# A change to a kernel

A Trainium2 kernel in raw Bass. Each change is traced through the code before it is run; then its result is given, and at the end why.

## The inputs

From the reference program:

~~~python
kernel_name = 'mk_adj_resnorm_d2_adj_r2_05a495'
~~~

The reference program's inputs, by name, type and shape:

~~~text
x: float32 [64, 128, 128]
adj: float32 [128, 128]
L0_gnn_Wg0: float32 [128, 128]
L0_gnn_bg0: float32 [128]
L0_gnn_Wg1: float32 [128, 128]
L0_gnn_bg1: float32 [128]
L0_gnn_Wih: float32 [4, 512, 128]
L0_gnn_Whh: float32 [4, 512, 128]
L0_gnn_bih: float32 [4, 512]
L0_gnn_bhh: float32 [4, 512]
L1_gnn_W1: float32 [256, 128]
L1_gnn_b1: float32 [256]
L1_gnn_g1: float32 [256]
L1_gnn_be1: float32 [256]
L1_gnn_W2: float32 [128, 256]
L1_gnn_b2: float32 [128]
L1_gnn_g2: float32 [128]
L1_gnn_be2: float32 [128]
~~~

## The kernel

This version passes the check below. Parts that the changes do not touch are left out, as marked.

~~~python
import concourse.bass as bass
from concourse import mybir
from concourse.alu_op_type import AluOpType as ALU
from contextlib import ExitStack
F32 = mybir.dt.float32
F32R = mybir.dt.float32r
ACT = mybir.ActivationFunctionType
AX = mybir.AxisListType
B, T, D = 64, 128, 128
HID = 256
HALVES = HID // D
GATES = 4
I, F, G, O = range(GATES)
SKIPS = 4
NB = 4
COLS = NB * T
SLOTS = 2
CHUNKS = B // NB
EPS = 1e-5
FUNCS = {I: ACT.Sigmoid, F: ACT.Sigmoid, G: ACT.Tanh, O: ACT.Sigmoid}
ROW_BIH, ROW_BHH = 0, SKIPS * GATES
ROW_BG0 = 2 * SKIPS * GATES
# ... lines 23 to 28 left out
NROWS = ROW_BE2 + 1
def lstm_plan(p):
    windows = T // p
    per_chunk = 8 if windows % 16 == 0 else 7
    return per_chunk, windows // (per_chunk * SLOTS)
def gates_of(step):
    return [I, G, O] if step == 0 else [I, G, F, O]
def need(engine, counter, value):
    if not (isinstance(value, int) and value <= 0):
        engine.wait_ge(counter, value)
def at_chunk(j, stage):
    c = j - stage
    return None if isinstance(c, int) and not 0 <= c < CHUNKS else c
def pipelined(engine, lag, unroll, iteration):
    first = -(-(lag + SLOTS) // unroll) * unroll
    for j in range(first):
        iteration(j, j % unroll)
    with engine.Fori(first, CHUNKS - unroll + 1, unroll) as j:
        for n in range(unroll):
            iteration(j + n, n)
    for j in range(CHUNKS, CHUNKS + lag):
        iteration(j, j % unroll)
def build(nc, x, adj, Wg0, bg0, Wg1, bg1, Wih, Whh, bih, bhh, W1, b1, g1, be1, W2, b2, g2, be2, out):
# ... lines 52 to 54 left out
    with kept:
        def sb(name, shape, dt=F32, where=kept):
            return where.enter_context(nc.sbuf_tensor(name, shape, dt))
        def sem(name):
            return kept.enter_context(nc.semaphore(name))
        H_hi = sb("H_hi", [128, T, B], F32R)
        H_lo = sb("H_lo", [128, T, B], F32R)
        ident = sb("ident", [128, 128])
        a_hatT = sb("a_hatT", [128, T])
        w1T = sb("w1T", [128, HALVES, D])
# ... lines 65 to 67 left out
        bank = [kept.enter_context(nc.psum_tensor(f"bank{n}", [128, COLS], F32)) for n in range(8)]
# ... lines 69 to 78 left out
def first_gnn(nc, sb, sem, mem, bank, x_v, adj, Wg0, bg0, Wg1, bg1, Wih, Whh, bih, bhh, W1, b1, g1, be1,
              W2, b2, g2, be2, H_hi, H_lo, ident, a_hatT, w1T, w2T, cols, gate_bias, w_hi, w_lo):
    AGG, H1, Z2, H2, CELL = 0, 1, 2, 3, 5
    P1_GATES = gates_of(0)
    NG = len(P1_GATES)
    def tile(name, shape, dt=F32):
        return sb(name, shape, dt, mem)
    adj_sb = tile("adj_sb", [128, T])
# ... lines 87 to 101 left out
    GROUPS = [(0, 0)] + [(p, k) for p in range(1, SKIPS) for k in range(2)]
    w_nat = [tile(f"w_nat{n}", [128, GATES, D]) for n in range(len(GROUPS))]
    xs = [tile(f"xs{k}", [128, NB, D]) for k in range(SLOTS)]
    agg = tile("agg", [128, COLS])
# ... lines 106 to 129 left out
    agg_made, agg_out = sem("agg_made"), sem("agg_out")
# ... lines 131 to 137 left out
    P_ADJ, P_ROWS, P_W, P_HAT, P_LSTM = 1, 2, 3, 4, 5
    LATE = {CHUNKS + k: (1 + 2 * k, 2 + 2 * k) for k in range(len(GROUPS) // 2)}
    def group_bank(n):
        return agg_bank if n and n % 2 == 0 else spare
    def by_gate(ap):
        return ap.rearrange("p (g d) -> p g d", g=GATES)
    def load_lstm_weights(engine, n):
        p, k = GROUPS[n]
        engine.dma_start(w_nat[n][:, :, :], (Wih, Whh)[k][p].rearrange("(g h) d -> h g d", g=GATES)).then_inc(w_in[n], 16)
    VECTORS = ((ROW_BIH, bih.rearrange("p (g h) -> (p g) h", g=GATES), SKIPS * GATES),
# ... lines 148 to 151 left out
    VECTORS_BY_ACT = 4
    def load_vector(engine, n, counter):
        row, v, size = VECTORS[n]
        engine.dma_start(rows[row:row + size, :], v).then_inc(counter, 16)
    with nc.Block() as block:
        @block.sync
        def _(sp):
            def load_x(k):
                sp.dma_start(xs[k][:, :, :], x_v[:, k * NB:(k + 1) * NB, :]).then_inc(x_in[k], 16)
            sp.dma_start(adj_sb[:, :], adj).then_inc(adj_in, 16)
            load_x(0)
            sp.dma_start(bg1_row[:, :], bg1.rearrange("(o d) -> o d", o=1)).then_inc(wg_in, 16)
            sp.dma_start(wg0[:, :], Wg0).then_inc(wg_in, 16)
            sp.dma_start(wg1[:, :], Wg1).then_inc(wg_in, 16)
            load_x(1)
            load_lstm_weights(sp, 0)
            with sp.Fori(SLOTS, CHUNKS - SLOTS + 1, SLOTS) as c:
                for k in range(SLOTS):
                    sp.wait_ge(agg_made, c + (k - SLOTS + 1))
                    sp.dma_start(xs[k][:, :, :], x_v[:, bass.ds((c + k) * NB, NB), :]).then_inc(x_in[k], 16)
        @block.gpsimd
        def _(pool):
            nc.gpsimd.memset(ident[:, :], 0.0).then_inc(ident_zero, 1)
            nc.gpsimd.memset(ones[:, :], 1.0).then_inc(ones_made, 1)
            pool.wait_ge(ident_zero, 1)
            nc.gpsimd.affine_select(out=ident[:, :], in_=ident[:, :], compare_op=ALU.not_equal, fill=1.0, base=0,
                                    pattern=[[-1, 128]], channel_multiplier=1).then_inc(ident_made, 1)
            for n in range(VECTORS_BY_ACT, len(VECTORS)):
                load_vector(pool, n, rows_by_pool)
            pool.dma_start(w1_nat[:, :, :], W1.rearrange("(n h) d -> h n d", n=HALVES)).then_inc(small_in, 16)
            pool.dma_start(w2_nat[:, :, :], W2.rearrange("o (n h) -> o n h", n=HALVES)).then_inc(small_in, 16)
            for n in range(1, len(GROUPS)):
                load_lstm_weights(pool, n)
        @block.tensor
        def _(pe):
            def weight_group(n):
                pe.wait_ge(w_in[n], 16)
                need(pe, prep_lo, n - 1)
                for g in range(GATES):
                    last = nc.tensor.transpose(group_bank(n)[:, g * D:(g + 1) * D], w_nat[n][:, g, :], ident[:, :])
                last.then_inc(prep_made, 1)
            def early(j):
                if j == 0:
                    pe.wait_ge(rows_by_act, 16 * VECTORS_BY_ACT)
                    pe.wait_ge(rows_by_pool, 16 * (len(VECTORS) - VECTORS_BY_ACT))
                    nc.tensor.transpose(bank[1][:, 0:NROWS], rows[:, :], ident[0:NROWS, 0:NROWS])
                    pe.wait_ge(act_prep, 1)
                    nc.tensor.matmul(bank[1][:, 128:256], ones[:, :], adjT[:, :], start=True, stop=True).then_inc(prep_made, 1)
                if j == 1:
                    pe.wait_ge(small_in, 32)
# ... lines 202 to 206 left out
                    pe.wait_ge(dve_prep, 7)
                    nc.tensor.transpose(bank[3][:, 0:T], a_half[:, :], ident[:, :]).then_inc(prep_made, 1)
                if j == 2:
                    weight_group(0)
# ... lines 211 to 218 left out
            pe.wait_ge(ones_made, 1)
            nc.tensor.matmul(bank[0][:, 128:256], ones[0:1, :], bg1_row[:, :], start=True, stop=True).then_inc(prep_made, 1)
            pe.wait_ge(act_prep, 1)
            def iteration(j, n):
                c, k = at_chunk(j, CELL), (n - CELL) % SLOTS
                if c is not None:
                    need(pe, gates_out, c * NG)
                    pe.wait_ge(h2_lo_out, c + 1)
                    for g in P1_GATES:
                        ps = gate_bank[g][:, :]
                        nc.tensor.matmul(ps, w_hi[0][0][:, g, :], h2_hi[k][:, :], start=True, stop=False)
                        nc.tensor.matmul(ps, w_hi[0][0][:, g, :], h2_lo[k][:, :], start=False, stop=False)
                        nc.tensor.matmul(ps, w_lo[0][0][:, g, :], h2_hi[k][:, :], start=False, stop=True).then_inc(gates_made, 1)
                c = at_chunk(j, H2)
                if c is not None:
# ... lines 234 to 245 left out
                if c is not None:
                    pe.wait_ge(agg_out, c + 1)
                    nc.tensor.matmul(h1_bank[:, :], wg0[:, :], agg[:, :], start=True, stop=True).then_inc(pre1_made, 1)
                c = at_chunk(j, AGG)
                if c is not None:
                    pe.wait_ge(x_in[n % SLOTS], (c - n % SLOTS) * (16 // SLOTS) + 16)
                    for b in range(NB):
                        last = nc.tensor.matmul(agg_bank[:, b * T:(b + 1) * T], xs[n % SLOTS][:, b, :], adjT[:, :], start=True, stop=True)
                    last.then_inc(agg_made, 1)
                if isinstance(j, int):
                    early(j)
# ... lines 257 to 260 left out
        def _(act):
            for n in range(VECTORS_BY_ACT):
                load_vector(act, n, rows_by_act)
            def weight_group(n):
                p, k = GROUPS[n]
                act.wait_ge(prep_made, P_LSTM + n)
                nc.scalar.copy(w_hi[p][k][:, :, :], by_gate(group_bank(n)[:, :])).then_inc(prep_hi, 1)
            def early(j):
                if j == 0:
                    act.wait_ge(dve_prep, 5)
                    nc.scalar.activation(degs[:, 6:7], degs[:, 4:5], ACT.Sqrt).then_inc(root_out, 1)
                if j == 1:
                    act.wait_ge(prep_made, P_W)
                    nc.scalar.copy(w1T[:, :, :], bank[2][:, 0:2 * D].rearrange("p (n d) -> p n d", n=HALVES))
                    nc.scalar.copy(w2T[:, :, :], bank[2][:, 2 * D:4 * D].rearrange("p (n d) -> p n d", n=HALVES)).then_inc(act_prep, 1)
                if j == 2:
                    weight_group(0)
            act.wait_ge(prep_made, P_ADJ)
            nc.scalar.copy(adjT[:, :], bank[0][:, 0:T]).then_inc(act_prep, 1)
            nc.scalar.copy(bg1_all[:, 0, :], bank[0][:, 128:256])
            nc.scalar.copy(a_normT[:, :], bank[0][:, 256:384]).then_inc(act_prep, 1)
            def iteration(j, n):
                lstm = at_chunk(j, CELL)
                if lstm is not None:
                    need(act, state_made, lstm)
                    for k, g in enumerate(P1_GATES):
                        act.wait_ge(gates_made, lstm * NG + (k + 1))
                        nc.scalar.activation(gate[g][:, :], gate_bank[g][:, :], FUNCS[g],
                                             bias=gate_bias[:, g:g + 1]).then_inc(gates_out, 1)
                c, k = at_chunk(j, H2), (n - H2) % SLOTS
                if c is not None:
                    act.wait_ge(h2_made, c + 1)
                    nc.scalar.activation(h2_hi[k][:, :], h2_bank[:, :], ACT.Relu).then_inc(h2_hi_out, 1)
                c = at_chunk(j, H1)
                if c is not None:
                    act.wait_ge(pre1_out, c + 1)
                    nc.scalar.activation(h1[:, :, :], pre1[:, :, :], ACT.Relu).then_inc(h1_out, 1)
                if lstm is not None:
                    act.wait_ge(cell_made, lstm + 1)
                    nc.scalar.activation(cell_tanh[:, :], cell[:, :], ACT.Tanh).then_inc(tanh_out, 1)
                c = at_chunk(j, AGG)
                if c is not None:
                    act.wait_ge(agg_made, c + 1)
                    nc.scalar.copy(agg[:, :], agg_bank[:, :]).then_inc(agg_out, 1)
                if isinstance(j, int):
                    early(j)
                    for n in LATE.get(j, ()):
                        weight_group(n)
            pipelined(act, CELL, SLOTS, iteration)
        @block.vector
        def _(dve):
            done = [0]
            def step(ins):
                done[0] += 1
                ins.then_inc(dve_prep, 1)
                dve.wait_ge(dve_prep, done[0])
            def weight_group(n):
                p, k = GROUPS[n]
                dve.wait_ge(prep_hi, n + 1)
                nc.vector.tensor_tensor(w_lo[p][k][:, :, :], by_gate(group_bank(n)[:, :]), w_hi[p][k][:, :, :].bitcast(F32),
                                        ALU.subtract).then_inc(prep_lo, 1)
            def early(j):
                if j == 0:
# ... lines 324 to 329 left out
                    nc.vector.tensor_scalar(agg_bias[:, 0, :], bank[1][:, 128:256], cols[:, ROW_BG0:ROW_BG0 + 1], None,
                                            ALU.mult).then_inc(bias_made, 1)
                    dve.wait_ge(bias_made, 1)
                if j == 1:
# ... lines 334 to 347 left out
            def iteration(j, n):
                lstm = at_chunk(j, CELL)
                if lstm is not None:
                    dve.wait_ge(gates_out, lstm * NG + 2)
                    nc.vector.tensor_tensor(cell[:, :], gate[I][:, :], gate[G][:, :], ALU.mult).then_inc(cell_made, 1)
                c = at_chunk(j, H1)
                if c is not None:
                    dve.wait_ge(pre1_made, c + 1)
                    need(dve, h1_out, c)
                    nc.vector.tensor_tensor(pre1[:, :, :], h1_bank[:, :].rearrange("p (b t) -> p b t", b=NB),
                                            agg_bias[:, :, :].to_broadcast([128, NB, T]), ALU.add).then_inc(pre1_out, 1)
                c = at_chunk(j, Z2)
                if c is not None:
                    dve.wait_ge(z2_made, c + 1)
                    nc.vector.tensor_tensor(z2[:, :, :], z2_bank[:, :].rearrange("p (b t) -> p b t", b=NB),
                                            bg1_all[:, :, :].to_broadcast([128, NB, D]), ALU.add).then_inc(z2_out, 1)
                c, k = at_chunk(j, H2), (n - H2) % SLOTS
                if c is not None:
                    dve.wait_ge(h2_hi_out, c + 1)
                    nc.vector.scalar_tensor_tensor(out=h2_lo[k][:, :], in0=h2_bank[:, :], scalar=0.0, in1=h2_hi[k][:, :].bitcast(F32),
                                                   op0=ALU.max, op1=ALU.subtract).then_inc(h2_lo_out, 1)
                if lstm is not None:
                    dve.wait_ge(gates_out, lstm * NG + 3)
                    dve.wait_ge(tanh_out, lstm + 1)
                    nc.vector.tensor_tensor(state[:, :], gate[O][:, :], cell_tanh[:, :], ALU.mult).then_inc(state_made, 1)
                if lstm is not None:
                    here = bass.ds(lstm * NB, NB)
                    by_time = state[:, :].rearrange("p (b t) -> p t b", b=NB)
                    dve.wait_ge(state_made, lstm + 1)
                    nc.vector.tensor_copy(H_hi[:, :, here], by_time).then_inc(state_hi_out, 1)
                    dve.wait_ge(state_hi_out, lstm + 1)
                    nc.vector.tensor_tensor(H_lo[:, :, here], by_time, H_hi[:, :, here].bitcast(F32), ALU.subtract)
# ... lines 380 to 384 left out
def lstms(nc, sb, sem, mem, bank, H_hi, H_lo, gate_bias, w_hi, w_lo):
# ... lines 386 to 400 left out
    START = GATES
# ... lines 402 to 408 left out
    def positions(buf, i, p, per_chunk, x, step):
        first = i * (SLOTS * per_chunk) + x * per_chunk
        grouped = buf[:, 0:T // p * p, :].rearrange("d (w s) b -> d w s b", s=p)
        return grouped[:, bass.ds(first, per_chunk), step, :]
    def earlier(i, p):
        covered, read = (SLOTS * lstm_plan(q)[0] * q for q in (p - 1, p))
        return i * (read // covered) + -(-read // covered)
    with nc.Block() as block:
        @block.gpsimd
        def _(pool):
            for counters in (gates_made, gates_out, cell_made, tanh_out, state_out, forgot, split):
                for x in range(SLOTS):
                    pool.sem_inc(counters[x], START)
        @block.tensor
        def _(pe):
            for p, per_chunk, iters, at, per in plan:
                n = per_chunk * B
                with pe.Fori(0, iters) as i:
                    if p > 2:
                        _, _, _, at0, per0 = plan[p - 3]
                        for y in range(SLOTS):
                            pe.wait_ge(state_out[y], earlier(i, p) * per0["steps"] + at0["steps"])
                    gate_no = 0
                    for step in range(p):
                        gates = gates_of(step)
                        before = gates_of(step - 1 if step > 0 else p - 1)
                        for x in range(SLOTS):
                            in_hi = positions(H_hi, i, p, per_chunk, x, step)
                            in_lo = positions(H_lo, i, p, per_chunk, x, step)
                            for g in gates:
                                ps = bank[x * GATES + g][:, 0:n]
                                if g in before:
                                    pe.wait_ge(gates_out[x], i * per["gates"] + (
                                        at["gates"] + gate_no - len(before) + before.index(g) + 1))
                                nc.tensor.matmul(ps, w_hi[p - 1][0][:, g, :], in_hi, start=True, stop=False)
                                nc.tensor.matmul(ps, w_hi[p - 1][0][:, g, :], in_lo, start=False, stop=False)
                                last = nc.tensor.matmul(ps, w_lo[p - 1][0][:, g, :], in_hi, start=False, stop=step == 0)
                                if step == 0:
                                    last.then_inc(gates_made[x], 1)
                        if step > 0:
                            for x in range(SLOTS):
                                pe.wait_ge(state_out[x], i * per["steps"] + (at["steps"] + step))
                                for g in gates:
                                    ps = bank[x * GATES + g][:, 0:n]
                                    nc.tensor.matmul(ps, w_hi[p - 1][1][:, g, :], state_hi[x][:, 0:n], start=False, stop=False)
                                    nc.tensor.matmul(ps, w_hi[p - 1][1][:, g, :], state_lo[x][:, 0:n], start=False, stop=False)
                                    nc.tensor.matmul(ps, w_lo[p - 1][1][:, g, :], state_hi[x][:, 0:n],
                                                     start=False, stop=True).then_inc(gates_made[x], 1)
                        gate_no += len(gates)
        @block.scalar
        def _(act):
            for p, per_chunk, iters, at, per in plan:
                n = per_chunk * B
                def gate_functions(i, x, step, gate_no, which):
                    for k in which:
                        g, j = gates_of(step)[k], (p - 1) * GATES + gates_of(step)[k]
                        act.wait_ge(gates_made[x], i * per["gates"] + (at["gates"] + gate_no + k + 1))
                        nc.scalar.activation(act_sb[x][g][:, 0:n], bank[x * GATES + g][:, 0:n], FUNCS[g],
                                             bias=gate_bias[:, j:j + 1]).then_inc(gates_out[x], 1)
                def tanh_of_cell(i, x, step):
                    act.wait_ge(cell_made[x], i * per["steps"] + (at["steps"] + step + 1))
                    nc.scalar.activation(cell_tanh[x][:, 0:n], cell[x][:, 0:n], ACT.Tanh).then_inc(tanh_out[x], 1)
                with act.Fori(0, iters) as i:
                    gate_no = 0
                    for step in range(p):
                        count = len(gates_of(step))
                        for x in range(SLOTS):
                            if step == 0:
                                act.wait_ge(split[x], i * (2 * per["steps"]) + (2 * (at["steps"] - START) + START - 1))
                            gate_functions(i, x, step, gate_no, range(2))
                            if x > 0:
                                tanh_of_cell(i, x - 1, step)
                            gate_functions(i, x, step, gate_no, range(2, count))
                        tanh_of_cell(i, SLOTS - 1, step)
                        gate_no += count
        @block.vector
        def _(dve):
            base_forgot = START
            for p, per_chunk, iters, at, per in plan:
                n = per_chunk * B
                per_forgot = 2 * (p - 1)
                def cell_input(i, x, step, gate_no):
                    gate = act_sb[x]
                    dve.wait_ge(gates_out[x], i * per["gates"] + (at["gates"] + gate_no + 2))
                    target, counter = (cell[x], cell_made[x]) if step == 0 else (cell_in[x], forgot[x])
                    nc.vector.tensor_tensor(target[:, 0:n], gate[I][:, 0:n], gate[G][:, 0:n], ALU.mult).then_inc(counter, 1)
                def cell_update(i, x, step, gate_no):
                    gate = act_sb[x]
                    dve.wait_ge(gates_out[x], i * per["gates"] + (at["gates"] + gate_no + 3))
                    nc.vector.tensor_tensor(cell[x][:, 0:n], gate[F][:, 0:n], cell[x][:, 0:n], ALU.mult).then_inc(forgot[x], 1)
                    dve.wait_ge(forgot[x], i * per_forgot + (base_forgot + 2 * step))
                    nc.vector.tensor_tensor(cell[x][:, 0:n], cell[x][:, 0:n], cell_in[x][:, 0:n], ALU.add).then_inc(cell_made[x], 1)
                def new_state(i, x, step, gate_no):
                    dve.wait_ge(gates_out[x], i * per["gates"] + (at["gates"] + gate_no + len(gates_of(step))))
                    dve.wait_ge(tanh_out[x], i * per["steps"] + (at["steps"] + step + 1))
                    nc.vector.tensor_tensor(state[x][:, 0:n], act_sb[x][O][:, 0:n], cell_tanh[x][:, 0:n],
                                            ALU.mult).then_inc(split[x], 1)
                def split_state(i, x, step):
                    if step == p - 1:
                        to_hi = positions(H_hi, i, p, per_chunk, x, step)
                        to_lo = positions(H_lo, i, p, per_chunk, x, step)
                        st = state[x][:, 0:n].rearrange("p (w b) -> p w b", b=B)
                    else:
                        to_hi, to_lo, st = state_hi[x][:, 0:n], state_lo[x][:, 0:n], state[x][:, 0:n]
                    done = i * (2 * per["steps"]) + 2 * (at["steps"] - START + step) + START
                    dve.wait_ge(split[x], done + 1)
                    nc.vector.tensor_copy(to_hi, st).then_inc(split[x], 1)
                    dve.wait_ge(split[x], done + 2)
                    nc.vector.tensor_tensor(to_lo, st, to_hi.bitcast(F32), ALU.subtract).then_inc(state_out[x], 1)
                with dve.Fori(0, iters) as i:
                    gate_no = 0
                    for step in range(p):
                        for x in range(SLOTS):
                            cell_input(i, x, step, gate_no)
                            if x > 0:
                                new_state(i, x - 1, step, gate_no)
                            if step > 0:
                                cell_update(i, x, step, gate_no)
                            if x > 0:
                                split_state(i, x - 1, step)
                        new_state(i, SLOTS - 1, step, gate_no)
                        split_state(i, SLOTS - 1, step)
                        gate_no += len(gates_of(step))
                base_forgot += iters * per_forgot
def second_gnn(nc, sb, sem, mem, bank, x_v, out_v, H_hi, H_lo, ident, a_hatT, w1T, w2T, cols):
    x1 = sb("x1", [128, B, D])
    hid = [sb(f"hid{n}", [128, B * T]) for n in range(HALVES)]
    o_all = hid[0]
    RING = 4
    xr = [sb(f"xr{k}", [128, NB, D]) for k in range(SLOTS)]
    h_sum = [sb(f"h_sum{k}", [128, NB, T]) for k in range(SLOTS)]
    res = [sb(f"res{k}", [128, NB, D]) for k in range(SLOTS)]
    normed = [sb(f"normed{k}", [128, NB, D]) for k in range(RING)]
    hh = [sb(f"hh{k}", [128, HALVES, COLS]) for k in range(SLOTS)]
    agg = [hh[k][:, 0, :] for k in range(SLOTS)]
    x1_plus = h_sum
    st = [sb(f"st{k}", [128, NB, 6]) for k in range(RING)]
    sums = [sb(f"sums{k}", [128, NB, 2]) for k in range(RING)]
    diff, sqdiff, mean, var_sum, root, rstd, shift_row = (
        [sb(f"{n}{k}", [128, NB, 1]) for k in range(RING)]
        for n in ("diff", "sqdiff", "mean", "var_sum", "root", "rstd", "shift_row"))
    eps = sb("eps", [128, 1])
    warm = sb("warm", [128, 1])
    ones = sb("ones2", [128, 128])
    diag_scale, diag_shift = sb("diag_scale", [128, D]), sb("diag_shift", [128, D])
    shift_all = sb("shift_all", [128, 1, D])
    bst = [sb(f"bst{n}", [128, CHUNKS, 6]) for n in range(3)]
    bmv = sb("bmv", [128, 3, 2])
    broot, brs, scale, mshift, shift = (sb(n, [128, 3, 1]) for n in ("broot", "brs", "scale", "mshift", "shift"))
    xr_in = [sem(f"xr_in{k}") for k in range(SLOTS)]
    stored = [sem(f"stored{k}") for k in range(RING)]
    ones_made = sem("ones2_made")
    eps_made, bn_root, bn_step, bn1_done, bn2_done = (sem(n) for n in ("eps_made", "bn_root", "bn_step", "bn1_done", "bn2_done"))
    hsum_out, hT_made, res_out = (sem(n) for n in ("hsum_out", "hT_made", "res_out"))
    x1_kept = [sem(f"x1_kept{k}") for k in range(SLOTS)]
    st_out, sums_out, sqdiff_out, var_out, root_out, rstd_out, shift_out, part_a, part_b = (
        sem(n) for n in ("st_out", "sums_out", "sqdiff_out", "var_out", "ln_root_out", "rstd_out", "shift_out", "part_a", "part_b"))
    agg_made, agg_out, hid_made, hid_out, bst_out = (sem(n) for n in ("agg2_made", "agg2_out", "hid_made", "hid_out", "bst_out"))
    hh_out, o_made, o_out, ost_out = (sem(n) for n in ("hh_out", "o_made", "o_out", "ost_out"))
    diags_made, shift_all_made, shift_all_out, plus_out, mix_made = (
        sem(n) for n in ("diags_made", "shift_all_made", "shift_all_out", "plus_out", "mix_made"))
    TURN, LN, LN_END, AGG, HIDDEN, STATS = 0, 1, 2, 3, 5, 7
    MIX, START, END_DVE, END_ACT = range(4)
    def ln_stats(dve, c, past, k, rows):
        for b in range(NB):
            last = nc.vector.bn_stats(st[k][:, b, :], rows(b))
        last.then_inc(st_out, 1)
    def ln_sums(dve, c, past, k):
        dve.wait_ge(st_out, c + (past + 1))
        nc.vector.tensor_tensor(sums[k][:, :, :], st[k][:, :, 1:3], st[k][:, :, 4:6], ALU.add)
        nc.vector.tensor_tensor(diff[k][:, :, 0], st[k][:, :, 1], st[k][:, :, 4], ALU.subtract).then_inc(sums_out, 1)
    def ln_mean(dve, c, past, k):
        dve.wait_ge(sums_out, c + (past + 1))
        nc.vector.tensor_scalar(mean[k][:, :, 0], sums[k][:, :, 0], 0.5, None, ALU.mult)
        nc.vector.scalar_tensor_tensor(out=sqdiff[k][:, :, 0], in0=diff[k][:, :, 0], scalar=D / 4, in1=diff[k][:, :, 0],
                                       op0=ALU.mult, op1=ALU.mult).then_inc(sqdiff_out, 1)
    def ln_var(dve, c, past, k):
        dve.wait_ge(sqdiff_out, c + (past + 1))
        nc.vector.tensor_tensor(var_sum[k][:, :, 0], sqdiff[k][:, :, 0], sums[k][:, :, 1], ALU.add).then_inc(var_out, 1)
    def ln_root(act, c, past, k):
        act.wait_ge(var_out, c + (past + 1))
        nc.scalar.activation(root[k][:, :, 0], var_sum[k][:, :, 0], ACT.Sqrt, bias=eps[:, 0:1], scale=1.0 / D).then_inc(root_out, 1)
    def ln_rstd(dve, c, past, k):
        dve.wait_ge(root_out, c + (past + 1))
        nc.vector.reciprocal(rstd[k][:, :, 0], root[k][:, :, 0]).then_inc(rstd_out, 1)
    def ln_shift(dve, c, past, k):
        dve.wait_ge(rstd_out, c + (past + 1))
        nc.vector.scalar_tensor_tensor(out=shift_row[k][:, :, 0], in0=mean[k][:, :, 0], scalar=-1.0, in1=rstd[k][:, :, 0],
                                       op0=ALU.mult, op1=ALU.mult).then_inc(shift_out, 1)
    def ln_by_act(act, c, past, k, rows, target, batches):
        act.wait_ge(shift_out, c + (past + 1))
        for b in batches:
            last = nc.scalar.activation(target[:, b, :], rows(b), ACT.Identity, bias=shift_row[k][:, b, :],
                                        scale=rstd[k][:, b, :])
        last.then_inc(part_a, 1)
    def ln_by_dve(k, rows, target, batches):
        for b in batches:
            last = nc.vector.tensor_scalar(target[:, b, :], rows(b), mean[k][:, b, 0:1], rstd[k][:, b, 0:1],
                                           ALU.subtract, ALU.mult)
        last.then_inc(part_b, 1)
    def res_rows(k):
        return lambda b: res[k][:, b, :]
    def mix_bank(ring):
        return bank[RING + ring]
    def mix_rows(ring):
        return lambda b: mix_bank(ring)[:, b * D:(b + 1) * D]
    ACT1, DVE1 = range(0, 3), range(3, NB)
    ACT3, DVE3 = range(0, 3), range(3, NB)
    def batch_norm(dve, count, which, gain, bias, done):
        lo, hi = which[0], which[-1] + 1
        for n in which:
            last = nc.vector.bn_aggr(bmv[:, n, :], bst[n][:, :, :].rearrange("p c s -> p (c s)"))
        last.then_inc(bn_step, 1)
        dve.wait_ge(bn_root, count // 4 + 1)
        nc.vector.reciprocal(brs[:, lo:hi, 0], broot[:, lo:hi, 0]).then_inc(bn_step, 1)
        dve.wait_ge(bn_step, count + 2)
        nc.vector.tensor_tensor(scale[:, lo:hi, 0], brs[:, lo:hi, 0], gain, ALU.mult).then_inc(bn_step, 1)
        dve.wait_ge(bn_step, count + 3)
        nc.vector.tensor_tensor(mshift[:, lo:hi, 0], bmv[:, lo:hi, 0], scale[:, lo:hi, 0], ALU.mult).then_inc(bn_step, 1)
        dve.wait_ge(bn_step, count + 4)
        nc.vector.tensor_tensor(shift[:, lo:hi, 0], bias, mshift[:, lo:hi, 0], ALU.subtract).then_inc(done, 1)
    def columns(c):
        return bass.ds(c * COLS, COLS)
    def batches_of(c):
        return bass.ds(c * NB, NB)
    with nc.Block() as block:
        @block.sync
        def _(sp):
            def keep(c, k):
                sp.wait_ge(part_a, c + 1)
                sp.wait_ge(part_b, c + 1)
                sp.dma_start(x1[:, batches_of(c), :], normed[k][:, :, :]).then_inc(x1_kept[k], 16)
            for k in range(SLOTS):
                sp.dma_start(xr[k][:, :, :], x_v[:, k * NB:(k + 1) * NB, :]).then_inc(xr_in[k], 16)
            with sp.Fori(SLOTS, CHUNKS - SLOTS + 1, SLOTS) as c:
                for k in range(SLOTS):
                    sp.wait_ge(res_out, c + (k - SLOTS + 1))
                    sp.dma_start(xr[k][:, :, :], x_v[:, batches_of(c + k), :]).then_inc(xr_in[k], 16)
                    keep(c + (k - SLOTS), k)
            for c in range(CHUNKS - SLOTS, CHUNKS):
                keep(c, c % SLOTS)
            with sp.Fori(0, CHUNKS - RING + 1, RING) as c:
                for k in range(RING):
                    sp.wait_ge(part_a, c + (CHUNKS + k + 1))
                    sp.wait_ge(part_b, c + (CHUNKS + k + 1))
                    sp.dma_start(out_v[:, batches_of(c + k), :], normed[k][:, :, :]).then_inc(stored[k], 16)
            for k in range(RING):
                sp.wait_ge(stored[k], 16 * (CHUNKS // RING) + 16)
        @block.gpsimd
        def _(pool):
            for k in range(RING):
                pool.sem_inc(stored[k], 16)
            nc.gpsimd.memset(eps[:, :], EPS).then_inc(eps_made, 1)
            nc.gpsimd.memset(ones[:, :], 1.0).then_inc(ones_made, 1)
            def sum_parts(c, n):
                k = n % SLOTS
                need(pool, hT_made, c + (1 - SLOTS))
                nc.gpsimd.tensor_tensor(h_sum[k][:, :, :].rearrange("p b t -> p t b"), H_hi[:, :, batches_of(c)].bitcast(F32),
                                        H_lo[:, :, batches_of(c)].bitcast(F32), ALU.add).then_inc(hsum_out, 1)
            def plus_shift(c, n):
                k = n % SLOTS
                need(pool, mix_made, c + (1 - SLOTS))
                nc.gpsimd.tensor_tensor(x1_plus[k][:, :, :], x1[:, batches_of(c), :],
                                        shift_all[:, :, :].to_broadcast([128, NB, D]), ALU.add).then_inc(plus_out, 1)
            pipelined(pool, 0, SLOTS, sum_parts)
            pool.wait_ge(hT_made, CHUNKS)
            for k in range(SLOTS):
                pool.wait_ge(x1_kept[k], 16 * (CHUNKS // SLOTS))
            pool.wait_ge(shift_all_out, 1)
            pipelined(pool, 0, SLOTS, plus_shift)
        @block.tensor
        def _(pe):
            def first_pass(j, n):
                c, k = at_chunk(j, HIDDEN), (n - HIDDEN) % SLOTS
                if c is not None:
                    pe.wait_ge(agg_out, c + 1)
                    need(pe, hid_out, c + (1 - SLOTS))
                    for h in range(HALVES):
                        last = nc.tensor.matmul(bank[4 + 2 * k + h][:, :], w1T[:, h, :], agg[k], start=True, stop=True)
                    last.then_inc(hid_made, 1)
                c, k = at_chunk(j, AGG), (n - AGG) % SLOTS
                if c is not None:
                    pe.wait_ge(part_a, c + 1)
                    pe.wait_ge(part_b, c + 1)
                    need(pe, agg_out, c + (1 - SLOTS))
                    for b in range(NB):
                        last = nc.tensor.matmul(bank[2 + k][:, b * T:(b + 1) * T], normed[k][:, b, :], a_hatT[:, :], start=True, stop=True)
                    last.then_inc(agg_made, 1)
                c, k = at_chunk(j, TURN), (n - TURN) % SLOTS
                if c is not None:
                    pe.wait_ge(hsum_out, c + 1)
                    need(pe, res_out, c + (1 - SLOTS))
                    for b in range(NB):
                        last = nc.tensor.transpose(bank[k][:, b * D:(b + 1) * D], h_sum[k][:, b, :], ident[:, :])
                    last.then_inc(hT_made, 1)
            def second_pass(c, n):
                k = n % SLOTS
                pe.wait_ge(hh_out, c + 1)
                need(pe, o_out, c + (1 - SLOTS))
                for h in range(HALVES):
                    last = nc.tensor.matmul(bank[k][:, :], w2T[:, h, :], hh[k][:, h, :], start=h == 0, stop=h == HALVES - 1)
                last.then_inc(o_made, 1)
            def third_pass(c):
                ring, k = c % RING, c % SLOTS
                need(pe, part_a, c + (CHUNKS + 1 - RING))
                need(pe, part_b, c + (CHUNKS + 1 - RING))
                for b in range(NB):
                    nc.tensor.matmul(mix_rows(ring)(b), o_all[:, c * COLS + b * T:c * COLS + (b + 1) * T], diag_scale[:, :], start=b == 0, stop=False)
                pe.wait_ge(plus_out, c + 1)
                nc.tensor.matmul(mix_bank(ring)[:, :], ident[:, :], x1_plus[k][:, :, :].rearrange("p b d -> p (b d)"),
                                 start=False, stop=True).then_inc(mix_made, 1)
            pipelined(pe, HIDDEN, SLOTS, first_pass)
            pipelined(pe, 0, SLOTS, second_pass)
            pe.wait_ge(ones_made, 1)
            pe.wait_ge(diags_made, 1)
            nc.tensor.matmul(bank[2][:, 0:D], ones[:, :], diag_shift[:, :], start=True, stop=True).then_inc(shift_all_made, 1)
            for c in range(CHUNKS):
                third_pass(c)
        @block.scalar
        def _(act):
            act.wait_ge(eps_made, 1)
            nc.scalar.activation(warm[:, :], eps[:, :], ACT.Sqrt)
            def first_pass(j, n):
                c, k = at_chunk(j, HIDDEN), (n - HIDDEN) % SLOTS
                if c is not None:
                    act.wait_ge(hid_made, c + 1)
                    for h in range(HALVES):
                        last = nc.scalar.activation(hid[h][:, columns(c)], bank[4 + 2 * k + h][:, :],
                                                    ACT.Identity, bias=cols[:, ROW_B1 + h:ROW_B1 + h + 1])
                    last.then_inc(hid_out, 1)
                c, k = at_chunk(j, LN_END), (n - LN_END) % SLOTS
                if c is not None:
                    ln_by_act(act, c, 0, k, res_rows(k), normed[k], ACT1)
                c, k = at_chunk(j, AGG), (n - AGG) % SLOTS
                if c is not None:
                    act.wait_ge(agg_made, c + 1)
                    nc.scalar.copy(agg[k], bank[2 + k][:, :]).then_inc(agg_out, 1)
                c, k = at_chunk(j, LN), (n - LN) % SLOTS
                if c is not None:
                    ln_root(act, c, 0, k)
            def second_pass(c, n):
                k = n % SLOTS
                need(act, o_made, c + (1 - SLOTS))
                for h in range(HALVES):
                    last = nc.scalar.activation(hh[k][:, h, :], hid[h][:, columns(c)],
                                                ACT.Relu, bias=shift[:, h, :], scale=scale[:, h, :])
                last.then_inc(hh_out, 1)
            def third_pass(j, n):
                c, ring = at_chunk(j, END_ACT), (n - END_ACT) % RING
                if c is not None:
                    act.wait_ge(part_b, c + (CHUNKS + 1))
                    ln_by_act(act, c, CHUNKS, ring, mix_rows(ring), normed[ring], ACT3)
                c, ring = at_chunk(j, START), (n - START) % RING
                if c is not None:
                    ln_root(act, c, CHUNKS, ring)
            pipelined(act, HIDDEN, SLOTS, first_pass)
            act.wait_ge(bn_step, 1)
            nc.scalar.activation(broot[:, 0:2, 0], bmv[:, 0:2, 1], ACT.Sqrt, bias=eps[:, 0:1]).then_inc(bn_root, 1)
            act.wait_ge(bn1_done, 1)
            pipelined(act, 0, SLOTS, second_pass)
            act.wait_ge(bn_step, 5)
            nc.scalar.activation(broot[:, 2:3, 0], bmv[:, 2:3, 1], ACT.Sqrt, bias=eps[:, 0:1]).then_inc(bn_root, 1)
            act.wait_ge(shift_all_made, 1)
            nc.scalar.copy(shift_all[:, 0, :], bank[2][:, 0:D]).then_inc(shift_all_out, 1)
            pipelined(act, END_ACT, RING, third_pass)
        @block.vector
        def _(dve):
            def first_pass(j, n):
                start, k = at_chunk(j, LN), (n - LN) % SLOTS
                end, e = at_chunk(j, LN_END), (n - LN_END) % SLOTS
                stats = at_chunk(j, STATS)
                def hidden_stats(h):
                    if stats is not None:
                        ins = nc.vector.bn_stats(bst[h][:, bass.ds(stats, 1), :].rearrange("p c s -> p (c s)"), hid[h][:, columns(stats)])
                        if h == HALVES - 1:
                            ins.then_inc(bst_out, 1)
                if stats is not None:
                    dve.wait_ge(hid_out, stats + 1)
                hidden_stats(0)
                if end is not None:
                    need(dve, x1_kept[e], (end - e) * (16 // SLOTS))
                    need(dve, agg_made, end + (1 - SLOTS))
                    ln_rstd(dve, end, 0, e)
                if start is not None:
                    dve.wait_ge(hT_made, start + 1)
                    dve.wait_ge(xr_in[k], (start - k) * (16 // SLOTS) + 16)
                    need(dve, part_a, start + (1 - SLOTS))
                    nc.vector.tensor_tensor(res[k][:, :, :], bank[k][:, :].rearrange("p (b d) -> p b d", b=NB),
                                            xr[k][:, :, :], ALU.add).then_inc(res_out, 1)
                if end is not None:
                    ln_shift(dve, end, 0, e)
                    ln_by_dve(e, res_rows(e), normed[e], DVE1)
                if start is not None:
                    dve.wait_ge(res_out, start + 1)
                    ln_stats(dve, start, 0, k, res_rows(k))
                    ln_sums(dve, start, 0, k)
                hidden_stats(1)
                if start is not None:
                    ln_mean(dve, start, 0, k)
                    ln_var(dve, start, 0, k)
            def second_pass(c, n):
                k = n % SLOTS
                dve.wait_ge(o_made, c + 1)
                nc.vector.tensor_scalar(o_all[:, columns(c)], bank[k][:, :], cols[:, ROW_B2:ROW_B2 + 1], None, ALU.add).then_inc(o_out, 1)
                dve.wait_ge(o_out, c + 1)
                nc.vector.bn_stats(bst[2][:, bass.ds(c, 1), :].rearrange("p c s -> p (c s)"), o_all[:, columns(c)]).then_inc(ost_out, 1)
            def third_pass(j, n):
                start, k = at_chunk(j, START), (n - START) % RING
                end, e = at_chunk(j, END_DVE), (n - END_DVE) % RING
                if start is not None:
                    dve.wait_ge(mix_made, start + 1)
                    ln_stats(dve, start, CHUNKS, k, mix_rows(k))
                if end is not None:
                    ln_rstd(dve, end, CHUNKS, e)
                if start is not None:
                    ln_sums(dve, start, CHUNKS, k)
                if end is not None:
                    dve.wait_ge(stored[e], (end - e) * (16 // RING) + 16)
                    ln_shift(dve, end, CHUNKS, e)
                if start is not None:
                    ln_mean(dve, start, CHUNKS, k)
                if end is not None:
                    ln_by_dve(e, mix_rows(e), normed[e], DVE3)
                if start is not None:
                    ln_var(dve, start, CHUNKS, k)
            pipelined(dve, STATS, SLOTS, first_pass)
            dve.wait_ge(bst_out, CHUNKS)
            batch_norm(dve, 0, [0, 1], cols[:, ROW_G1:ROW_G1 + 2], cols[:, ROW_BE1:ROW_BE1 + 2], bn1_done)
            pipelined(dve, 0, SLOTS, second_pass)
            dve.wait_ge(ost_out, CHUNKS)
            batch_norm(dve, 4, [2], cols[:, ROW_G2:ROW_G2 + 1], cols[:, ROW_BE2:ROW_BE2 + 1], bn2_done)
            dve.wait_ge(bn2_done, 1)
            nc.vector.tensor_scalar(diag_scale[:, :], ident[:, :], scale[:, 2, :], None, ALU.mult)
            nc.vector.tensor_scalar(diag_shift[:, :], ident[:, :], shift[:, 2, :], None, ALU.mult).then_inc(diags_made, 1)
            for k in range(SLOTS):
                dve.wait_ge(x1_kept[k], 16 * (CHUNKS // SLOTS))
            pipelined(dve, END_DVE, RING, third_pass)
_INS = ["x", "adj", "L0_gnn_Wg0", "L0_gnn_bg0", "L0_gnn_Wg1", "L0_gnn_bg1", "L0_gnn_Wih", "L0_gnn_Whh", "L0_gnn_bih",
        "L0_gnn_bhh", "L1_gnn_W1", "L1_gnn_b1", "L1_gnn_g1", "L1_gnn_be1", "L1_gnn_W2", "L1_gnn_b2", "L1_gnn_g2",
        "L1_gnn_be2"]
def kernel(**inputs):
# ... lines 850 to 855 left out
    for name in _INS:
        a = _np.ascontiguousarray(inputs[name])
        arrays[f"in_{name}_dram"] = a
        args.append(nc.dram_tensor(f"in_{name}_dram", a.shape, _mybir.dt.from_np(a.dtype), kind="ExternalInput").ap())
    args.append(nc.dram_tensor("out_dram", (B, T, D), _mybir.dt.float32, kind="ExternalOutput").ap())
# ... lines 861 to 864 left out
~~~

## The check

Each version is built for the chip and then run in the instruction-level simulator with its race detector on. The run must end, and the outputs must be finite and agree with the reference within bounds. A version can fail by a data race, a semaphore race, a deadlock, NaN or inf, wrong values, a read of memory that it has not written, or a refusal by the build. The simulator fills memory that was never written with NaN and refuses most reads of bytes that still belong to an earlier tile.

## Change 1, to the kernel above

~~~diff
--- before.py
+++ after.py
@@ -558,6 +558,7 @@
     xr_in = [sem(f"xr_in{k}") for k in range(SLOTS)]
     stored = [sem(f"stored{k}") for k in range(RING)]
     ones_made = sem("ones2_made")
+    centred = sem("centred")
     eps_made, bn_root, bn_step, bn1_done, bn2_done = (sem(n) for n in ("eps_made", "bn_root", "bn_step", "bn1_done", "bn2_done"))
     hsum_out, hT_made, res_out = (sem(n) for n in ("hsum_out", "hT_made", "res_out"))
     x1_kept = [sem(f"x1_kept{k}") for k in range(SLOTS)]
@@ -612,7 +613,7 @@
         return bank[RING + ring]
     def mix_rows(ring):
         return lambda b: mix_bank(ring)[:, b * D:(b + 1) * D]
-    ACT1, DVE1 = range(0, 3), range(3, NB)
+    ACT1, POOL1 = range(0, 3), range(3, NB)
     ACT3, DVE3 = range(0, 3), range(3, NB)
     def batch_norm(dve, count, which, gain, bias, done):
         lo, hi = which[0], which[-1] + 1
@@ -660,17 +661,28 @@
                 pool.sem_inc(stored[k], 16)
             nc.gpsimd.memset(eps[:, :], EPS).then_inc(eps_made, 1)
             nc.gpsimd.memset(ones[:, :], 1.0).then_inc(ones_made, 1)
-            def sum_parts(c, n):
-                k = n % SLOTS
-                need(pool, hT_made, c + (1 - SLOTS))
-                nc.gpsimd.tensor_tensor(h_sum[k][:, :, :].rearrange("p b t -> p t b"), H_hi[:, :, batches_of(c)].bitcast(F32),
-                                        H_lo[:, :, batches_of(c)].bitcast(F32), ALU.add).then_inc(hsum_out, 1)
+            def first_pass(j, n):
+                c, k = at_chunk(j, TURN), n % SLOTS
+                if c is not None:
+                    need(pool, hT_made, c + (1 - SLOTS))
+                    nc.gpsimd.tensor_tensor(h_sum[k][:, :, :].rearrange("p b t -> p t b"), H_hi[:, :, batches_of(c)].bitcast(F32),
+                                            H_lo[:, :, batches_of(c)].bitcast(F32), ALU.add).then_inc(hsum_out, 1)
+                c, k = at_chunk(j, LN_END), (n - LN_END) % SLOTS
+                if c is not None:
+                    pool.wait_ge(shift_out, c + 1)
+                    mine = slice(POOL1.start, POOL1.stop)
+                    shape = [128, len(POOL1), D]
+                    nc.gpsimd.tensor_tensor(normed[k][:, mine, :], res[k][:, mine, :], mean[k][:, mine, :].to_broadcast(shape),
+                                            ALU.subtract).then_inc(centred, 1)
+                    pool.wait_ge(centred, c + 1)
+                    nc.gpsimd.tensor_tensor(normed[k][:, mine, :], normed[k][:, mine, :], rstd[k][:, mine, :].to_broadcast(shape),
+                                            ALU.mult).then_inc(part_b, 1)
             def plus_shift(c, n):
                 k = n % SLOTS
                 need(pool, mix_made, c + (1 - SLOTS))
                 nc.gpsimd.tensor_tensor(x1_plus[k][:, :, :], x1[:, batches_of(c), :],
                                         shift_all[:, :, :].to_broadcast([128, NB, D]), ALU.add).then_inc(plus_out, 1)
-            pipelined(pool, 0, SLOTS, sum_parts)
+            pipelined(pool, LN_END, SLOTS, first_pass)
             pool.wait_ge(hT_made, CHUNKS)
             for k in range(SLOTS):
                 pool.wait_ge(x1_kept[k], 16 * (CHUNKS // SLOTS))
@@ -679,6 +691,13 @@
         @block.tensor
         def _(pe):
             def first_pass(j, n):
+                c, k = at_chunk(j, TURN), (n - TURN) % SLOTS
+                if c is not None:
+                    pe.wait_ge(hsum_out, c + 1)
+                    need(pe, res_out, c + (1 - SLOTS))
+                    for b in range(NB):
+                        last = nc.tensor.transpose(bank[k][:, b * D:(b + 1) * D], h_sum[k][:, b, :], ident[:, :])
+                    last.then_inc(hT_made, 1)
                 c, k = at_chunk(j, HIDDEN), (n - HIDDEN) % SLOTS
                 if c is not None:
                     pe.wait_ge(agg_out, c + 1)
@@ -694,18 +713,11 @@
                     for b in range(NB):
                         last = nc.tensor.matmul(bank[2 + k][:, b * T:(b + 1) * T], normed[k][:, b, :], a_hatT[:, :], start=True, stop=True)
                     last.then_inc(agg_made, 1)
-                c, k = at_chunk(j, TURN), (n - TURN) % SLOTS
-                if c is not None:
-                    pe.wait_ge(hsum_out, c + 1)
-                    need(pe, res_out, c + (1 - SLOTS))
-                    for b in range(NB):
-                        last = nc.tensor.transpose(bank[k][:, b * D:(b + 1) * D], h_sum[k][:, b, :], ident[:, :])
-                    last.then_inc(hT_made, 1)
             def second_pass(c, n):
                 k = n % SLOTS
-                pe.wait_ge(hh_out, c + 1)
                 need(pe, o_out, c + (1 - SLOTS))
                 for h in range(HALVES):
+                    pe.wait_ge(hh_out, c * HALVES + (h + 1))
                     last = nc.tensor.matmul(bank[k][:, :], w2T[:, h, :], hh[k][:, h, :], start=h == 0, stop=h == HALVES - 1)
                 last.then_inc(o_made, 1)
             def third_pass(c):
@@ -729,6 +741,16 @@
             act.wait_ge(eps_made, 1)
             nc.scalar.activation(warm[:, :], eps[:, :], ACT.Sqrt)
             def first_pass(j, n):
+                c, k = at_chunk(j, LN_END), (n - LN_END) % SLOTS
+                if c is not None:
+                    ln_by_act(act, c, 0, k, res_rows(k), normed[k], ACT1)
+                c, k = at_chunk(j, LN), (n - LN) % SLOTS
+                if c is not None:
+                    ln_root(act, c, 0, k)
+                c, k = at_chunk(j, AGG), (n - AGG) % SLOTS
+                if c is not None:
+                    act.wait_ge(agg_made, c + 1)
+                    nc.scalar.copy(agg[k], bank[2 + k][:, :]).then_inc(agg_out, 1)
                 c, k = at_chunk(j, HIDDEN), (n - HIDDEN) % SLOTS
                 if c is not None:
                     act.wait_ge(hid_made, c + 1)
@@ -736,23 +758,12 @@
                         last = nc.scalar.activation(hid[h][:, columns(c)], bank[4 + 2 * k + h][:, :],
                                                     ACT.Identity, bias=cols[:, ROW_B1 + h:ROW_B1 + h + 1])
                     last.then_inc(hid_out, 1)
-                c, k = at_chunk(j, LN_END), (n - LN_END) % SLOTS
-                if c is not None:
-                    ln_by_act(act, c, 0, k, res_rows(k), normed[k], ACT1)
-                c, k = at_chunk(j, AGG), (n - AGG) % SLOTS
-                if c is not None:
-                    act.wait_ge(agg_made, c + 1)
-                    nc.scalar.copy(agg[k], bank[2 + k][:, :]).then_inc(agg_out, 1)
-                c, k = at_chunk(j, LN), (n - LN) % SLOTS
-                if c is not None:
-                    ln_root(act, c, 0, k)
             def second_pass(c, n):
                 k = n % SLOTS
                 need(act, o_made, c + (1 - SLOTS))
                 for h in range(HALVES):
-                    last = nc.scalar.activation(hh[k][:, h, :], hid[h][:, columns(c)],
-                                                ACT.Relu, bias=shift[:, h, :], scale=scale[:, h, :])
-                last.then_inc(hh_out, 1)
+                    nc.scalar.activation(hh[k][:, h, :], hid[h][:, columns(c)],
+                                         ACT.Relu, bias=shift[:, h, :], scale=scale[:, h, :]).then_inc(hh_out, 1)
             def third_pass(j, n):
                 c, ring = at_chunk(j, END_ACT), (n - END_ACT) % RING
                 if c is not None:
@@ -793,11 +804,11 @@
                     dve.wait_ge(hT_made, start + 1)
                     dve.wait_ge(xr_in[k], (start - k) * (16 // SLOTS) + 16)
                     need(dve, part_a, start + (1 - SLOTS))
+                    need(dve, part_b, start + (1 - SLOTS))
                     nc.vector.tensor_tensor(res[k][:, :, :], bank[k][:, :].rearrange("p (b d) -> p b d", b=NB),
                                             xr[k][:, :, :], ALU.add).then_inc(res_out, 1)
                 if end is not None:
                     ln_shift(dve, end, 0, e)
-                    ln_by_dve(e, res_rows(e), normed[e], DVE1)
                 if start is not None:
                     dve.wait_ge(res_out, start + 1)
                     ln_stats(dve, start, 0, k, res_rows(k))
~~~

### Trace

1. The diff, in order.
 - New semaphore `centred`.
 - `DVE1` becomes `POOL1` (batch 3).
 - Pool: `sum_parts` becomes `first_pass`, with h_sum at lag TURN=0 and, at lag LN_END=2, a subtract and a multiply into `normed[k][:, 3:4, :]`; increments `centred` and `part_b`; pipelined with lag 2.
 - PE: TURN (bank[k], h_sum[k], `hT_made`) moves ahead of HIDDEN and AGG.
 - PE second pass: one `hh_out` wait per half.
 - ACT: first-pass order becomes LN_END, LN, AGG, HIDDEN.
 - ACT second pass: `hh_out` increments per half.
 - DVE: adds `need(dve, part_b, start + (1 - SLOTS))` and drops `ln_by_dve` from the first pass.

2. Pool loop shape. CHUNKS=16. `pipelined(pool, 2, 2, ...)` gives first = 4: j=0..3 unrolled, the Fori covers 4..15, the tail is j=16,17. Sums run for c=0..15 and LN_END for c=0..15. So `hsum_out`, `centred` and `part_b` each gain 16. Slot parity holds: at j=4+n, (n-2)%2 equals c%2.

3. Operand legality. `mean[k][:, 3:4, :]` is [128,1,1], broadcast to [128,1,128] to match normed and res at [128,1,128]. All operands are F32 in SBUF, and no PSUM operand reaches Pool. Both inputs start at partition 0. `len(range(3,4))` is 1, and `.start` and `.stop` are 3 and 4. No other printed use of `DVE1` remains, because the third pass uses `DVE3`. One more semaphore is small against the 256 on the core, of which some are reserved; the printed second_gnn list comes to 41.

4. Does Pool's multiply read its own subtract too early? The Trainium skill on GPSIMD warns that consecutive Pool instructions are no barrier between cores. Here `then_inc(centred, 1)` is followed by `pool.wait_ge(centred, c + 1)`: c=0 waits 1, c=7 waits 8, c=15 waits 16. Only this subtract increments `centred`, so the read is ordered.

5. Are mean and rstd complete when Pool reads them? Pool waits `shift_out >= c+1`. `ln_shift` on DVE waits `rstd_out`, then itself reads mean and rstd. The mean write precedes `sqdiff`, which carries `sqdiff_out`, and `ln_var` waits for that; the Trainium skill describes the VectorE queue as strict FIFO. res[k] was waited through `res_out` before `ln_stats`. All reads follow their writers.

6. May Pool overwrite normed[k]? Its earlier readers are the x1 DMA and PE's AGG of chunk c-2. DVE waits `x1_kept[e]` for (end-e)*8 (end=2: 16; end=15, e=1: 112, seven stores) and `agg_made >= end-1` before `ln_rstd`, hence before `shift_out`. Pool inherits both through `shift_out`. ACT writes batches 0..2 and Pool batch 3, so they are disjoint.

7. Can DVE overwrite what Pool is still reading?
 - res[k], chunk s: the new wait is `part_b >= s-1`, so chunk s-2 is finished (s=2: 1; s=15: 14).
 - mean[k], chunk s: written by `ln_mean` later in the same iteration, after that wait.
 - rstd[k], chunk e: `ln_rstd` at j=e+2 stands before that iteration's wait. Is it covered? At j=e+1, start was e and the wait was `part_b >= e-1`, which covers chunk e-2. At the last trip, j=17 with e=15, the wait at j=16 was 14. The question closes on the added line.

8. `part_b` with two producers. Pool makes counts 1..16 and DVE 17 onward in the third pass. Could DVE increment before Pool's sixteenth? Before the third pass DVE waits `x1_kept[k] >= 128` for both slots, and each of those DMAs was issued after `part_b >= c+1` on SP. All 16 Pool increments therefore precede. The third-pass rewrites of mean and rstd are covered by the same chain. PE's `need` for c=0 is 13, already met.

9. PE order. TURN c still waits `hsum_out >= c+1` and `res_out >= c-1`, so bank[k] and h_sum[k] are protected. HIDDEN still precedes AGG: ACT's `copy(agg[k])` of chunk c waits `agg_made >= c+1`, and HIDDEN of c-2 sits before AGG c in iteration j=c+3. The skill states that matmuls complete in program order, so agg[k] is free. Banks 2+k and 4+2k+h keep their `agg_out` and `hid_out` waits.

10. Cycles, for iteration j.
 - Pool's sum j needs hT_made of j-2; its LN_END j-2 needs DVE j's shift.
 - DVE j needs hT_made of chunk j-1 (PE j-1), agg_made of chunk j-4 (PE j-1), part_a and part_b of chunk j-3 (ACT and Pool j-1), root of chunk j-2 (ACT j-1) and hid_out of chunk j-7 (ACT j-2).
 - PE j needs Pool's sum j (behind Pool j-1), res of chunk j-2 (DVE j-1), agg_out of j-5 (ACT j-2) and parts of j-3 (ACT and Pool j-1).
 - ACT j needs DVE j's shift and var, then PE j's agg_made and hid_made.
 
 No path returns to the same iteration: DVE j depends only on j-1, PE j on Pool's sum j and j-1. First trips: j=2, Pool sums chunk 2 after hT_made 1, then awaits shift 1; DVE j=2 needs hT_made 2, which PE produced at j=1. The tail behaves likewise, with no new sums. SP's load of chunk s stands behind keep(s-3), which needs parts from j=s-1, while DVE needs it at j=s+1. No deadlock.

11. ACT reorder. LN_END and LN now precede AGG and HIDDEN. root[k] of chunk c is written after `var_out >= c+1`; DVE's rstd of c-2 came an iteration earlier on DVE. No reader takes `part_a` as proof of an agg or hid write; those use `agg_out` and `hid_out`.

12. Second pass. ACT makes 2 `hh_out` per chunk; PE waits c*2+1 and c*2+2 (c=0: 1,2; c=7: 15,16; c=15: 31,32). No other waiter is printed. hh[k] is rewritten after `o_made >= c-1`, which follows both halves. For c=0, PE's write of bank[0] follows hh_out 1, which follows `bn1_done`, after all DVE reads of bank[0]. hh[k][:,0,:] aliases agg[k], and ACT had passed `hid_made` 16. `o_all` aliasing hid[0] is written only after `o_made >= c+1`, so both ACT reads are done.

13. Values. (res-mean)*rstd is what `ln_by_dve` computed; the shift path for batches 0..2 is unchanged.

14. Nothing open remains. The riskiest new access is Pool's read of res, mean and rstd against DVE's next writes; it is closed by `need(dve, part_b, start + (1 - SLOTS))`, with the previous iteration's wait serving rstd. The forecast is a pass, with small residual doubt over the size-1 broadcast operands.

Verdict before the run: it passes the check (chance of passing: 91 in 100).

### Result

The version passed the check.

## Why change 1 passed

A near version failed with a data race:

~~~text
RaceCondition: Single-core race (core 0)
WRITE(hh0) without proper synchronization with prior op READ(hh0) which is PE instruction #1358, but this WRITE is only synchronized with PE instructions through #1356.
Prior Instruction I-2724 :  PE Matmult out=[dt.float32@bank5_set:[[512, 128], [1, 512]]] in=[dt.float32@hh0_set:[[1024, 128], [1, 512]], dt.float32@w1T_set+128:[[256, 128], [1, 128]]] start_tensor_calc=True stop_tensor_calc=True tile_size=(128, 128) tile_position=(0, 0)  update:S[hid_made]++1
Current Instruction I-3063 : ACT TensorCopy wait:S[agg2_made]>=3 out=[dt.float32@hh0_set:[[1024, 128], [1, 512]]] in=[dt.float32@bank2_set:[[512, 128], [1, 512]]]  update:S[agg2_out]++1
~~~

From that version to this one:

~~~diff
--- before.py
+++ after.py
@@ -699,4 +699,11 @@
                         last = nc.tensor.transpose(bank[k][:, b * D:(b + 1) * D], h_sum[k][:, b, :], ident[:, :])
                     last.then_inc(hT_made, 1)
+                c, k = at_chunk(j, HIDDEN), (n - HIDDEN) % SLOTS
+                if c is not None:
+                    pe.wait_ge(agg_out, c + 1)
+                    need(pe, hid_out, c + (1 - SLOTS))
+                    for h in range(HALVES):
+                        last = nc.tensor.matmul(bank[4 + 2 * k + h][:, :], w1T[:, h, :], agg[k], start=True, stop=True)
+                    last.then_inc(hid_made, 1)
                 c, k = at_chunk(j, AGG), (n - AGG) % SLOTS
                 if c is not None:
@@ -707,11 +714,4 @@
                         last = nc.tensor.matmul(bank[2 + k][:, b * T:(b + 1) * T], normed[k][:, b, :], a_hatT[:, :], start=True, stop=True)
                     last.then_inc(agg_made, 1)
-                c, k = at_chunk(j, HIDDEN), (n - HIDDEN) % SLOTS
-                if c is not None:
-                    pe.wait_ge(agg_out, c + 1)
-                    need(pe, hid_out, c + (1 - SLOTS))
-                    for h in range(HALVES):
-                        last = nc.tensor.matmul(bank[4 + 2 * k + h][:, :], w1T[:, h, :], agg[k], start=True, stop=True)
-                    last.then_inc(hid_made, 1)
             def second_pass(c, n):
                 k = n % SLOTS
~~~

The tightest place is `agg[k]`, which is `hh[k][:, 0, :]` with only two slots. In the kernel before the change, ACT ran HIDDEN before AGG, so it waited for `hid_made` of chunk c-2 before its `copy(agg[k], ...)` of chunk c. The change puts ACT's HIDDEN last, so that wait now comes after the copy. What remains is `act.wait_ge(agg_made, c + 1)` together with PE's order: HIDDEN of c-2 is issued before AGG of c in iteration c+3. The Trainium skill's TensorE page says matmuls complete in program order, so `agg_made` covers the older read.

The near version had PE's HIDDEN after AGG. Its message shows ACT's copy into hh0 waiting for `agg2_made` >= 3, which is chunk 2. The unordered read is PE #1358 into bank5, that is 4 + 2*0 + 1: chunk 0, h = 1, the matmul that increments `hid_made`. Coverage ends at #1356, likely the last AGG matmul of chunk 2, with the two HIDDEN matmuls after it. Moving the block restores the cover.

Pool's new reads hold by `need(dve, part_b, start + (1 - SLOTS))`. What a run without that line would show: not run.

On a chip. No chip run of this version is shown, and a pass in the simulator leaves that open.

The trace in hindsight. The forecast was right. Step 9 decided it: it names the `agg[k]` overwrite and places HIDDEN of c-2 before AGG of c in iteration c+3, which is what the near version lacked.

Step 10 has a false summary: "DVE j depends only on j-1, PE j on Pool's sum j and j-1". For DVE, `hid_out` of chunk j-7 comes from ACT j-2, and for PE, `agg_out` of chunk j-5 comes from ACT j-2, as its own list says. Both are still earlier iterations, so the absence of a cycle stands.

Step 11 did not record that ACT's `hid_made` wait had moved behind the copy, and step 14 ranked Pool's reads as riskiest. The other numbers recount correctly, the 41 semaphores included. The pass settles the doubt over the size-1 broadcast operands as far as build and simulator go. No step rested on left-out lines.

To carry over. When stages are reordered inside a software-pipelined loop, check for each two-slot buffer which wait proved its old reader finished. If that wait now follows the overwrite, something before the overwrite must still prove the old reader finished, such as a wait on the increment of a compute instruction issued after the old reader on an engine that completes in order, as TensorE matmuls do.
